# A change to a kernel

A Trainium2 kernel in raw Bass. Each change is traced through the code before it is run; then its result is given, and at the end why.

## The inputs

From the reference program:

~~~python
kernel_name = 'mk_vit_tower_d1_tok_img1024_r4_d382f7'
~~~

The reference program's inputs, by name, type and shape:

~~~text
x: float32 [16, 3, 96, 96]
L0_tok_W: float32 [256, 768]
L0_tok_b: float32 [256]
L0_attn_ln1_w: float32 [256]
L0_attn_ln1_b: float32 [256]
L0_attn_ln2_w: float32 [256]
L0_attn_ln2_b: float32 [256]
L0_attn_att_tmk: float32 [1, 1, 256]
L0_attn_att_tmv: float32 [1, 1, 256]
L0_attn_att_tmr: float32 [1, 1, 256]
L0_attn_time_decay: float32 [256]
L0_attn_time_first: float32 [256]
L0_attn_Wk: float32 [256, 256]
L0_attn_Wv: float32 [256, 256]
L0_attn_Wr: float32 [256, 256]
L0_attn_Wo: float32 [256, 256]
L0_attn_ffn_tmk: float32 [1, 1, 256]
L0_attn_ffn_tmr: float32 [1, 1, 256]
L0_attn_Wkey: float32 [1024, 256]
L0_attn_Wrec: float32 [256, 256]
L0_attn_Wval: float32 [256, 1024]
L0_ffn_w_gate: float32 [768, 256]
L0_ffn_w_up: float32 [768, 256]
L0_ffn_w_down: float32 [256, 768]
~~~

## The kernel

This version passes the check below. Parts that the changes do not touch are left out, as marked.

~~~python
import concourse.bass as bass
from concourse import mybir
from contextlib import ExitStack
P = 128
D = 256
FB = D // P
IMGS, TOK = 16, 36
NT = IMGS * TOK
PATCH = 3 * 16 * 16
PK = PATCH // P
WARM = 5
WARM2 = 10
WARM4, WARM5 = 8, 14
PIECES = 3
CH = 2
CI = IMGS // CH
CT = NT // CH
TP = TOK + 1
PW = CI * TP
HK = 1024 // P
FF = 768
FK = FF // P
QB = 32
NQB = FF * D // P // QB
LN_EPS = 1e-5
NEG = -1e38
RND = 1.5 * 2.0 ** 23
WTOP = 1024.0
QMAX = 32767.0
TINY = 1e-12
VECS = ["L0_tok_b", "L0_attn_ln1_w", "L0_attn_ln1_b", "L0_attn_ln2_w", "L0_attn_ln2_b", "L0_attn_att_tmk",
        "L0_attn_att_tmv", "L0_attn_att_tmr", "L0_attn_time_decay", "L0_attn_time_first", "L0_attn_ffn_tmk",
        "L0_attn_ffn_tmr"]
def build(nc, patches_d, vecs_d, wtok_d, wk_d, wv_d, wr_d, wo_d, wrec_d, wkey_d, wval_d, wgate_d, wup_d,
# ... lines 35 to 37 left out
    ALU = mybir.AluOpType
    ACT = mybir.ActivationFunctionType
    AX = mybir.AxisListType
    ctx = ExitStack()
    with ctx:
        def sb(name, *shape, dtype=fp32):
            return ctx.enter_context(nc.sbuf_tensor(name, list(shape), dtype))
        def sem(name):
            return ctx.enter_context(nc.semaphore(name))
# ... lines 47 to 73 left out
        dev = sb("dev", P, FB, NT)
        sq = sb("sq", P, FB, NT)
        lnr = sb("lnr", P, CH, 2, CT)
# ... lines 77 to 80 left out
        PT = FB * IMGS * TP
        arena = sb("arena", P, 12 * PT)
        def padded(i, n=1):
            return arena[:, i * PT:(i + n) * PT].rearrange("p (b i t) -> p b i t", i=IMGS, t=TP)
# ... lines 85 to 90 left out
        def plain(i):
            return arena[:, i * PT:i * PT + FB * NT].rearrange("p (b t) -> p b t", t=NT)
# ... lines 93 to 96 left out
        tmp = sb("tmp", P, FB, NT)
        def big(i):
            return arena[:, i * FK * NT:(i + 1) * FK * NT].rearrange("p (k t) -> p k t", t=NT)
        gate, up, sig = big(0), big(1), big(2)
        def half(t, n, dtype):
            w = FK * NT // 2
            return t[:, n * w:(n + 1) * w].bitcast(dtype).rearrange("p (k t) -> p k t", t=NT)
        gate_q, sig_q = half(arena, 6, int16), half(arena, 7, uint16)
        up_q, silu_q = half(front, 0, int16), half(front, 1, int16)
        prod_q, prod_hi, prod_lo = half(arena, 6, int16), half(arena, 7, fp16), half(arena, 0, fp16)
# ... lines 107 to 109 left out
        mx = sb("mx", P, 5, FK)
# ... lines 111 to 114 left out
        fac = sb("fac", P, 5)
# ... lines 116 to 118 left out
        ps = ctx.enter_context(nc.psum_tensor("ps", [P, 8, 512], fp32))
# ... lines 120 to 128 left out
        wt_done, wt_hi_ready, wt_lo_ready = sem("wt_done"), sem("wt_hi_ready"), sem("wt_lo_ready")
        (tok_done, mean_done, var_done, k_done, v_done, r_done, o_done, rec_done, key_done, val_done) = (
            sem(n) for n in ("tok_done", "mean_done", "var_done", "k_done", "v_done", "r_done", "o_done",
                             "rec_done", "key_done", "val_done"))
        gate_done, up_done, down_done = sem("gate_done"), sem("up_done"), sem("down_done")
        h_ready, dev_ready, sq_ready, ln_ready, rstd_ready = (
            sem(n) for n in ("h_ready", "dev_ready", "sq_ready", "ln_ready", "rstd_ready"))
        norm_ready, x0_ready, hn_ready, dm_ready, mix_ready = (
            sem(n) for n in ("norm_ready", "x0_ready", "hn_ready", "dm_ready", "mix_ready"))
# ... lines 138 to 146 left out
        x1_ready, hx_ready, relu_ready, hid_ready = (
            sem(n) for n in ("x1_ready", "hx_ready", "relu_ready", "hid_ready"))
        soft_ready, logsig_ready, recsig_ready, gated_ready, h2_ready = (
            sem(n) for n in ("soft_ready", "logsig_ready", "recsig_ready", "gated_ready", "h2_ready"))
        mx_ready, mx1_ready, mxt_done, top_ready, topb_done, scale_step, scale_ready = (
            sem(n) for n in ("mx_ready", "mx1_ready", "mxt_done", "top_ready", "topb_done", "scale_step",
                             "scale_ready"))
        mxsilu_ready = sem("mxsilu_ready")
        xq_ready, xhi_ready, xlo_ready = sem("xq_ready"), sem("xhi_ready"), sem("xlo_ready")
        gate_ready, up_ready = sem("gate_ready"), sem("up_ready")
        gq_ready, sig_ready, sigq_ready, silu_ready = (
            sem(n) for n in ("gq_ready", "sig_ready", "sigq_ready", "silu_ready"))
        tq_ready, uq_ready, prod_ready, oq_ready, ohi_ready, olo_ready, out_sc_ready, out_ready = (
            sem(n) for n in ("tq_ready", "uq_ready", "prod_ready", "oq_ready", "ohi_ready", "olo_ready",
                             "out_sc_ready", "out_ready"))
        def cols(t, c):
            return t[:, :, c * CT:(c + 1) * CT]
        def imgs(t, c, b=None):
            t = cols(t, c) if b is None else t[:, b, c * CT:(c + 1) * CT]
            return t.rearrange("p b (i t) -> p b i t" if b is None else "p (i t) -> p i t", t=TOK)
        def now(t, c, b=None):
            s = slice(c * CI, (c + 1) * CI)
            return t[:, :, s, 1:TP] if b is None else t[:, b, s, 1:TP]
        def before(t, c, b=None):
            s = slice(c * CI, (c + 1) * CI)
            return t[:, :, s, 0:TOK] if b is None else t[:, b, s, 0:TOK]
        def run(t, c, b):
            return t[:, b, c * CI:(c + 1) * CI, :].rearrange("p i t -> p (i t)")
        def bank(n, count=1):
            return ps[:, n, 0:CT] if count == 1 else ps[:, n:n + count, 0:CT]
        def bank_imgs(n):
            return ps[:, n:n + 2, 0:CT].rearrange("p b (i t) -> p b i t", t=TOK)
        def twice(ap):
            return ap.unsqueeze(1).to_broadcast([P, FB, CT])
        TOKB, MEAN1, VAR1 = (0, 2), (4, 5), (6, 7)
        KB, VB, RB = (0, 6), (2, 0), (4, 2)
        WTB = (0, 1, 0, 1, 0, 1, 0, 1, 2)
        OB, MEAN2, VAR2, RECB, KEYB, VALB = (4, 0), (6, 0), (7, 1), (4, 0), (2, 3), (6, 4)
        MEAN3, VAR3 = (6, 2), (7, 3)
        MEAN, VAR = (MEAN1, MEAN2, MEAN3), (VAR1, VAR2, VAR3)
        MXT, TOPB = 6, 7
        block = ctx.enter_context(nc.Block())
        @block.sync
        def _(sp):
            for j in range(PIECES):
                s = slice(j * PK // PIECES, (j + 1) * PK // PIECES)
                sp.dma_start(wtok[:, s, :], wtok_d[:, s, :]).then_inc(dma["in_wtok%d" % j], 16)
                sp.dma_start(patches[:, 0, s, :], patches_d[:, 0, s, :]).then_inc(dma["in_patch0_%d" % j], 16)
            sp.dma_start(patches[:, 1, :, :], patches_d[:, 1, :, :]).then_inc(dma["in_patch1"], 16)
            sp.dma_start(wk[:, :, :], wk_d).then_inc(dma["in_wk"], 16)
            sp.dma_start(wv[:, :, :], wv_d).then_inc(dma["in_wv"], 16)
            sp.dma_start(wr[:, :, :], wr_d).then_inc(dma["in_wr"], 16)
            sp.dma_start(wo[:, :, :], wo_d).then_inc(dma["in_wo"], 16)
            sp.dma_start(wrec[:, :, :], wrec_d).then_inc(dma["in_wrec"], 16)
            sp.dma_start(wkey[:, :, :], wkey_d).then_inc(dma["in_wkey"], 16)
            sp.dma_start(wval[:, :, :], wval_d).then_inc(dma["in_wval"], 16)
            for i, w in enumerate((wgate_d, wup_d, wdown_d)):
                sp.dma_start(ffn_raw[:, i, :], w).then_inc(dma["in_ffn%d" % i], 16)
            for c in range(CH):
                for m in range(FB):
                    sp.wait_ge(out_ready, FB * c + m + 1)
                    sp.dma_start(out_d[:, m, c * CT:(c + 1) * CT], x0[:, m, c * CT:(c + 1) * CT])\
                        .then_inc(dma["stored"], 16)
            sp.wait_ge(dma["stored"], 16 * CH * FB)
        @block.gpsimd
        def _(pool):
# ... lines 213 to 226 left out
            def divide(i):
                w3 = ffn_raw[:, i, :].rearrange("p (n q) -> p n q", q=QB)
                pool.wait_ge(binv_ready, i + 1)
                pool.tensor_tensor(w3, w3, binv[:, i, :].unsqueeze(2).to_broadcast([P, NQB, QB]),
                                   ALU.mult).then_inc(wdiv_ready, 1)
            def rescale(i):
                w3 = ffn_raw[:, i, :].rearrange("p (n q) -> p n q", q=QB)
                pool.wait_ge(wround_ready, i + 1)
                pool.wait_ge(brel_ready, i + 1)
                pool.tensor_tensor(w3, w3, bmax[:, i, :].unsqueeze(2).to_broadcast([P, NQB, QB]),
                                   ALU.mult).then_inc(wq_ready, 1)
            def bonus(c):
                pool.wait_ge(exp23_ready, c + 1)
                pool.wait_ge(v_ready, c + 1)
                pool.tensor_tensor(imgs(tmp, c), now(ex[3], c), imgs(v, c), ALU.mult).then_inc(n2_ready, 1)
            def outer_norm(c):
                pool.wait_ge(rstd_ready, c + 1)
                pool.tensor_tensor(cols(x0, c), cols(dev, c), twice(lnr[:, c, 0, :]), ALU.mult)\
                    .then_inc(x0_ready, 1)
            def bring(c):
                pool.wait_ge(exp01_ready, c + 1)
                pool.wait_ge(v_ready, c + 1)
                pool.tensor_tensor(now(ev, c), now(ex[1], c), imgs(v, c), ALU.mult).then_inc(ev_ready, 1)
            def numerator(c):
                pool.wait_ge(n2_ready, c + 1)
                pool.wait_ge(part_ready, 2 * c + 2)
                pool.tensor_tensor(cols(num, c), cols(num, c), cols(tmp, c), ALU.add).then_inc(num_ready, 1)
            outer_norm(0)
            outer_norm(1)
            bring(0)
            bonus(0)
            numerator(0)
            bring(1)
            bonus(1)
            numerator(1)
            def hx(c):
                pool.wait_ge(x1_ready, c + 1)
                pool.tensor_tensor(cols(h, c), cols(h, c), cols(x0, c), ALU.add).then_inc(hx_ready, 1)
            def squares(c):
                for m in range(HK):
                    pool.wait_ge(relu_ready, HK * c + m + 1)
                    t = hidden[:, m, c * CT:(c + 1) * CT]
                    pool.tensor_tensor(t, t, t, ALU.mult).then_inc(hid_ready, 1)
            hx(0)
            divide(0)
            divide(1)
            rescale(0)
            squares(0)
            rescale(1)
            hx(1)
            divide(2)
            rescale(2)
            squares(1)
            for m in range(FK):
                pool.wait_ge(sig_ready, m + 1)
                pool.tensor_scalar(sig_q[:, m, :], sig[:, m, :], 65536.0, 0.0, ALU.mult, ALU.add)\
                    .then_inc(sigq_ready, 1)
        @block.scalar
        def _(act):
            act.dma_start(vecs[:, :, :], vecs_d).then_inc(dma["in_vecs"], 16)
            act.preload_act_table_set("natural_log_exp_and_others")
            act.wait_ge(dma["in_vecs"], 16)
            act.activation(wneg[:, :], decay, ACT.Exp).then_inc(wneg_ready, 1)
            act.wait_ge(const_ready, 4)
            def embed(c, b):
                act.wait_ge(tok_done, FB * c + b + 1)
                act.activation(h[:, b, c * CT:(c + 1) * CT], bank(TOKB[c] + b), ACT.Identity,
                               bias=tok_b[:, b:b + 1]).then_inc(h_ready, 1)
            def square(n, c):
                act.wait_ge(dev_ready, CH * n + c + 1)
                act.activation(cols(sq, c), cols(dev, c), ACT.Square).then_inc(sq_ready, 1)
            def rstd(n, c):
                act.wait_ge(var_done, CH * n + c + 1)
                t = lnr[:, c, 0, :]
                act.activation(t, bank(VAR[n][c]), ACT.Ln, bias=eps1[:, :]).then_inc(ln_ready, 1)
                if n == 0:
                    act.activation(lnr[:, c, 1, :], bank(VAR[n][c]), ACT.Ln, bias=eps2[:, :],
                                   scale=1.0 + LN_EPS).then_inc(ln_ready, 1)
                    t = lnr[:, c, :, :]
                    act.wait_ge(ln_ready, 2 * (c + 1))
                else:
                    act.wait_ge(ln_ready, 2 * CH + CH * (n - 1) + c + 1)
                act.activation(t, t, ACT.Exp, scale=-0.5).then_inc(rstd_ready, 1)
            def key_out(c):
                act.wait_ge(k_done, c + 1)
                act.activation(now(kp, c), bank_imgs(KB[c]), ACT.Copy).then_inc(kp_ready, 1)
            def value_out(c):
                act.wait_ge(v_done, c + 1)
                act.activation(cols(v, c), bank(VB[c], 2), ACT.Copy).then_inc(v_ready, 1)
            def receptance_out(c):
                act.wait_ge(r_done, c + 1)
                act.activation(cols(ea, c), bank(RB[c], 2), ACT.Abs).then_inc(abs_ready, 1)
                act.wait_ge(abs_ready, c + 1)
                act.activation(cols(ea, c), cols(ea, c), ACT.Exp, scale=-1.0).then_inc(ea_ready, 1)
                act.activation(cols(z, c), bank(RB[c], 2), ACT.Copy).then_inc(z_ready, 1)
            def exps01(c):
                act.wait_ge(arg01_ready, c + 1)
                act.activation(now(ex01, c), now(ex01, c), ACT.Exp).then_inc(exp01_ready, 1)
            def exps23(c):
                act.wait_ge(diff_ready, FB * (c + 1))
                act.activation(now(ex[2], c), now(ex[3], c), ACT.Relu).then_inc(arg2_ready, 1)
                act.wait_ge(arg2_ready, c + 1)
                act.activation(now(ex[3], c), now(ex[3], c), ACT.Relu, scale=-1.0).then_inc(arg3_ready, 1)
                act.wait_ge(arg3_ready, c + 1)
                act.activation(now(ex23, c), now(ex23, c), ACT.Exp, scale=-1.0).then_inc(exp23_ready, 1)
            def lnden(c):
                act.wait_ge(scaled_ready, c + 1)
                act.activation(cols(den, c), cols(den, c), ACT.Ln).then_inc(lnden_ready, 1)
            def quot(c):
                act.wait_ge(logq_ready, c + 1)
                act.activation(cols(den, c), cols(den, c), ACT.Exp).then_inc(quot_ready, 1)
            def weights_out(g0, g1):
                flat = ffn_hi[:, :, :].rearrange("p a b -> p (a b)")
                for g in range(g0, g1):
                    act.wait_ge(wt_done, g + 1)
                    act.activation(flat[:, g * 512:(g + 1) * 512], ps[:, WTB[g], :], ACT.Copy)\
                        .then_inc(wt_hi_ready, 1)
            def soft(c):
                act.wait_ge(rec_done, c + 1)
                act.wait_ge(logq_ready, c + 1)
                act.wait_ge(scaled_ready, c + 1)
                act.activation(cols(z, c), bank(RECB[c], 2), ACT.Copy).then_inc(z_ready, 1)
                act.activation(cols(ea, c), bank(RECB[c], 2), ACT.Abs).then_inc(abs_ready, 1)
                act.wait_ge(abs_ready, CH + c + 1)
                act.activation(cols(ea, c), cols(ea, c), ACT.Exp, scale=-1.0).then_inc(ea_ready, 1)
                act.wait_ge(ea_ready, CH + c + 1)
                act.activation(cols(ea, c), cols(ea, c), ACT.Ln, bias=1.0).then_inc(soft_ready, 1)
            def recsig(c):
                act.wait_ge(logsig_ready, c + 1)
                act.activation(cols(ea, c), cols(ea, c), ACT.Exp).then_inc(recsig_ready, 1)
            def relu(c, m):
                act.wait_ge(key_done, HK * c + m + 1)
                if c == 0 and m == 0:
                    act.wait_ge(tok_done, FB * CH)
                act.activation(hidden[:, m, c * CT:(c + 1) * CT], bank(KEYB[m % 2]), ACT.Relu)\
                    .then_inc(relu_ready, 1)
            embed(0, 0)
            embed(0, 1)
            square(0, 0)
            embed(1, 0)
            rstd(0, 0)
            embed(1, 1)
            square(0, 1)
            key_out(0)
            rstd(0, 1)
            value_out(0)
            exps01(0)
            exps23(0)
            receptance_out(0)
            lnden(0)
            quot(0)
            key_out(1)
            value_out(1)
            exps01(1)
            receptance_out(1)
            exps23(1)
            square(1, 0)
            rstd(1, 0)
            lnden(1)
            quot(1)
            soft(0)
            for m in range(4):
                relu(0, m)
            square(1, 1)
            recsig(0)
            relu(0, 4)
            relu(0, 5)
            rstd(1, 1)
            relu(0, 6)
            relu(0, 7)
            soft(1)
# ... lines 398 to 412 left out
            act.preload_act_table_set("sigmoid_and_others")
            def evacuate(dst, i, done, ready, m):
                for c in range(CH):
                    act.wait_ge(done, CH * m + c + 1)
                    act.activation(dst[:, m, c * CT:(c + 1) * CT], bank((CH * m + c) % 6), ACT.Copy,
                                   scale=wrow[:, i, m:m + 1]).then_inc(ready, 1)
            def to_int(dst, src, i, m, ready):
                act.activation(dst[:, m, :], src[:, m, :], ACT.Copy, scale=fac[:, i:i + 1]).then_inc(ready, 1)
            act.wait_ge(wrow_ready, 3 * 2)
            for m in range(FK):
                evacuate(gate, 0, gate_done, gate_ready, m)
            act.wait_ge(scale_ready, 2)
            for m in range(FK):
                to_int(gate_q, gate, 1, m, gq_ready)
                evacuate(up, 1, up_done, up_ready, m)
                act.wait_ge(gq_ready, m + 1)
                act.activation(sig[:, m, :], gate_q[:, m, :], ACT.Sigmoid, scale=sc[:, 1:2])\
                    .then_inc(sig_ready, 1)
            act.wait_ge(scale_ready, 3)
            for m in range(FK):
                to_int(up_q, up, 2, m, uq_ready)
            act.wait_ge(scale_ready, 4)
            for m in range(FK):
                to_int(silu_q, sig, 3, m, tq_ready)
            weights_out(6, 9)
            act.wait_ge(scale_ready, 5)
            for m in range(FK):
                to_int(prod_q, up, 4, m, oq_ready)
        @block.vector
        def _(dve):
            def round_weights(i):
                dve.wait_ge(dma["in_ffn%d" % i], 16)
                w3 = ffn_raw[:, i, :].rearrange("p (n q) -> p n q", q=QB)
                dve.tensor_reduce(bmax[:, i, :], w3, AX.X, ALU.max, apply_absolute_value=True)\
                    .then_inc(bmax_ready, 1)
                dve.wait_ge(bmax_ready, i + 1)
                dve.tensor_scalar(bmax[:, i, :], bmax[:, i, :], 1.0 / 7.0, TINY, ALU.mult, ALU.max)\
                    .then_inc(bscale_ready, 1)
                dve.wait_ge(bscale_ready, i + 1)
                dve.reciprocal(binv[:, i, :], bmax[:, i, :]).then_inc(binv_ready, 1)
            def row_scales(i):
                blocks = FK if i < 2 else FB
                s3 = bmax[:, i, :].rearrange("p (m n) -> p m n", m=blocks)
                dve.tensor_reduce(wrow[:, i, 0:blocks], s3, AX.X, ALU.max).then_inc(wrow_ready, 1)
                dve.wait_ge(wrow_ready, 2 * i + 1)
                dve.reciprocal(wrinv[:, i, 0:blocks], wrow[:, i, 0:blocks]).then_inc(wrinv_ready, 1)
# ... lines 459 to 462 left out
                dve.tensor_scalar(wrow[:, i, 0:blocks], wrow[:, i, 0:blocks], 1.0 / WTOP, None, ALU.mult)\
                    .then_inc(wrow_ready, 1)
            def weights_low(g0, g1):
                flat, low = (t[:, :, :].rearrange("p a b -> p (a b)") for t in (ffn_hi, ffn_lo))
                for g in range(g0, g1):
                    s = slice(g * 512, (g + 1) * 512)
                    dve.wait_ge(wt_hi_ready, g + 1)
                    dve.tensor_tensor(low[:, s], ps[:, WTB[g], :], flat[:, s], ALU.subtract)\
                        .then_inc(wt_lo_ready, 1)
            def round_weights2(i):
                dve.wait_ge(wdiv_ready, i + 1)
                dve.tensor_scalar(ffn_raw[:, i, :], ffn_raw[:, i, :], RND, RND, ALU.add, ALU.subtract)\
                    .then_inc(wround_ready, 1)
            def deviation(n, c):
                src = x0 if n == 1 else h
                dve.wait_ge(mean_done, CH * n + c + 1)
                dve.tensor_tensor(cols(dev, c), cols(src, c), twice(bank(MEAN[n][c])), ALU.subtract)\
                    .then_inc(dev_ready, 1)
            def normalise(n, c):
                dve.wait_ge(rstd_ready, CH * n + c + 1)
                dst = tmp if n == 0 else dev
                dve.tensor_tensor(cols(dst, c), cols(dev, c), twice(lnr[:, c, 1 if n == 0 else 0, :]), ALU.mult)\
                    .then_inc(norm_ready, 1)
            def affine(n, c):
                dve.wait_ge(norm_ready, CH * n + c + 1)
                for b in range(FB):
                    w, o = ((ln1_w, ln1_b), (ln2_w, ln2_b))[n]
                    dve.tensor_scalar(now(hn, c, b), imgs(tmp if n == 0 else dev, c, b), w[:, b:b + 1], o[:, b:b + 1],
                                      ALU.mult, ALU.add).then_inc(hn_ready, 1)
            def shift(n, c):
                dve.wait_ge(hn_ready, FB * (CH * n + c + 1))
                if n == 1:
                    dve.wait_ge(rw_ready, c + 1)
                dve.tensor_tensor(imgs(dm, c), now(hn, c), before(hn, c), ALU.subtract).then_inc(dm_ready, 1)
            def mix(n, c, j):
                dve.wait_ge(dm_ready, CH * n + c + 1)
                dst, m = (((xk, tmk), (xv, tmv), (xr, tmr)) if n == 0 else ((xr, ftmr), (xk, ftmk)))[j]
                for b in range(FB):
                    dve.scalar_tensor_tensor(imgs(dst, c, b), imgs(dm, c, b), m[:, b:b + 1],
                                             before(hn, c, b), ALU.mult, ALU.add).then_inc(mix_ready, 1)
            def maxima(c):
                dve.wait_ge(kp_ready, c + 1)
                for b in range(FB):
                    dve.tensor_tensor_scan(run(pp, c, b), wseg[:, b, :, :].rearrange("p i t -> p (i t)"),
                                           run(kp, c, b), NEG, ALU.add, ALU.max).then_inc(pp_ready, 1)
            def exponents(c):
                dve.wait_ge(pp_ready, FB * (c + 1))
                for b in range(FB):
                    dve.scalar_tensor_tensor(now(ex[0], c, b), before(pp, c, b), wneg[:, b:b + 1],
                                             now(pp, c, b), ALU.add, ALU.subtract)
                dve.tensor_tensor(now(ex[1], c), now(kp, c), now(pp, c), ALU.subtract).then_inc(arg01_ready, 1)
            def bonus_exponents(c):
                for b in range(FB):
                    dve.scalar_tensor_tensor(now(ex[3], c, b), now(kp, c, b), first[:, b:b + 1],
                                             before(pp, c, b), ALU.add, ALU.subtract).then_inc(diff_ready, 1)
            def weight_state(c):
                dve.wait_ge(exp01_ready, c + 1)
                for b in range(FB):
                    dve.tensor_tensor_scan(run(bb, c, b), run(ex[0], c, b), run(ex[1], c, b), 0.0,
                                           ALU.mult, ALU.add).then_inc(state_ready, 1)
            def value_state(c):
                dve.wait_ge(ev_ready, c + 1)
                for b in range(FB):
                    dve.tensor_tensor_scan(run(aa, c, b), run(ex[0], c, b), run(ev, c, b), 0.0,
                                           ALU.mult, ALU.add).then_inc(state_ready, 1)
            def fraction(c):
                dve.wait_ge(exp23_ready, c + 1)
                dve.wait_ge(state_ready, 2 * FB * (c + 1))
                dve.tensor_tensor(imgs(den, c), now(ex[2], c), before(bb, c), ALU.mult).then_inc(part_ready, 1)
                dve.tensor_tensor(imgs(num, c), now(ex[2], c), before(aa, c), ALU.mult).then_inc(part_ready, 1)
                dve.wait_ge(part_ready, 2 * c + 1)
                dve.tensor_tensor(imgs(den, c), imgs(den, c), now(ex[3], c), ALU.add).then_inc(frac_ready, 1)
                dve.wait_ge(frac_ready, c + 1)
                dve.wait_ge(ea_ready, c + 1)
                dve.scalar_tensor_tensor(cols(den, c), cols(ea, c), 1.0, cols(den, c), ALU.add, ALU.mult)\
                    .then_inc(scaled_ready, 1)
            def logq(c):
                dve.wait_ge(lnden_ready, c + 1)
                dve.wait_ge(z_ready, c + 1)
                dve.scalar_tensor_tensor(cols(den, c), cols(z, c), 0.0, cols(den, c), ALU.min, ALU.subtract)\
                    .then_inc(logq_ready, 1)
            def rwkv(c):
                dve.wait_ge(quot_ready, c + 1)
                dve.wait_ge(num_ready, c + 1)
                dve.tensor_tensor(cols(xk, c), cols(num, c), cols(den, c), ALU.mult).then_inc(rw_ready, 1)
            def residual(c):
                dve.wait_ge(o_done, c + 1)
                dve.tensor_tensor(cols(x0, c), cols(x0, c), bank(OB[c], 2), ALU.add).then_inc(x1_ready, 1)
            def logsig(c):
                dve.wait_ge(soft_ready, c + 1)
                dve.scalar_tensor_tensor(cols(ea, c), cols(z, c), 0.0, cols(ea, c), ALU.min, ALU.subtract)\
                    .then_inc(logsig_ready, 1)
            def channel_out(c):
                dve.wait_ge(recsig_ready, c + 1)
                dve.wait_ge(hx_ready, c + 1)
                s = slice(c * CT, (c + 1) * CT)
                for b in range(FB):
                    dve.wait_ge(val_done, FB * c + b + 1)
                    dve.tensor_tensor(xv[:, b, s], ea[:, b, s], bank(VALB[c] + b), ALU.mult)\
                        .then_inc(gated_ready, 1)
                    dve.wait_ge(gated_ready, FB * c + b + 1)
                    dve.tensor_tensor(h[:, b, s], h[:, b, s], xv[:, b, s], ALU.add).then_inc(h2_ready, 1)
            dve.wait_ge(wneg_ready, 1)
            dve.tensor_scalar(wneg[:, :], wneg[:, :], -1.0, None, ALU.mult).then_inc(wneg_ready, 1)
            dve.wait_ge(wneg_ready, 2)
            dve.memset(wseg[:, :, :, 1:TP], 0.0).then_inc(wseg_ready, 1)
# ... lines 569 to 573 left out
            deviation(0, 0)
            normalise(0, 0)
            dve.wait_ge(const_ready, 10)
            affine(0, 0)
            shift(0, 0)
            mix(0, 0, 0)
            deviation(0, 1)
            mix(0, 0, 1)
            mix(0, 0, 2)
            maxima(0)
            exponents(0)
            bonus_exponents(0)
            normalise(0, 1)
            weight_state(0)
            affine(0, 1)
            value_state(0)
            fraction(0)
            shift(0, 1)
            logq(0)
            mix(0, 1, 0)
            rwkv(0)
            mix(0, 1, 1)
            mix(0, 1, 2)
            maxima(1)
            exponents(1)
            residual(0)
            bonus_exponents(1)
            deviation(1, 0)
            weight_state(1)
            value_state(1)
            fraction(1)
            normalise(1, 0)
            affine(1, 0)
            shift(1, 0)
            mix(1, 0, 0)
            mix(1, 0, 1)
            logq(1)
            rwkv(1)
            round_weights(0)
            logsig(0)
            round_weights(1)
            row_scales(0)
            residual(1)
            round_weights2(0)
            deviation(1, 1)
            row_scales(1)
            round_weights2(1)
            normalise(1, 1)
            affine(1, 1)
# ... lines 623 to 631 left out
            normalise(2, 0)
            dve.wait_ge(norm_ready, 2 * CH + 1)
            dve.tensor_reduce(mx[:, 0, 0:1], cols(dev, 0), AX.XY, ALU.max, apply_absolute_value=True)\
                .then_inc(mx_ready, 1)
# ... lines 636 to 639 left out
            normalise(2, 1)
            dve.wait_ge(norm_ready, 2 * CH + 2)
            dve.tensor_reduce(mx[:, 0, 1:2], cols(dev, 1), AX.XY, ALU.max, apply_absolute_value=True)\
                .then_inc(mx_ready, 1)
            def reduce_max(i, count, ready, seen):
                dve.wait_ge(ready, seen)
                dve.tensor_reduce(mx1[:, i:i + 1], mx[:, i, 0:count], AX.X, ALU.max).then_inc(mx1_ready, 1)
            def core_max(i):
                dve.wait_ge(mxt_done, i + 1)
                dve.tensor_reduce(top[0:1, i:i + 1], ps[0:1, MXT, 0:P], AX.X, ALU.max).then_inc(top_ready, 1)
            steps = [0]
            def small(ins):
                steps[0] += 1
                ins.then_inc(scale_step, 1)
                dve.wait_ge(scale_step, steps[0])
            def scale(i, one):
                dve.wait_ge(topb_done, i + 1)
                if one is None:
                    small(dve.tensor_scalar(sc[:, i:i + 1], ps[:, TOPB, 0:1], 1.0 / QMAX, TINY, ALU.mult, ALU.max))
                    dve.reciprocal(fac[:, i:i + 1], sc[:, i:i + 1]).then_inc(scale_ready, 1)
                    return
                small(dve.tensor_scalar(sc[:, i:i + 1], ps[:, TOPB, 0:1], one[1], TINY, ALU.mult, ALU.max))
                small(dve.reciprocal(isc[:, i:i + 1], sc[:, i:i + 1]))
                dve.tensor_scalar(fac[:, i:i + 1], isc[:, i:i + 1], one[0], None, ALU.mult).then_inc(scale_ready, 1)
            def worth(i, a, b):
                small(dve.tensor_scalar(raw[:, i:i + 1], a, b, None, ALU.mult))
                small(dve.tensor_scalar(unit[:, i:i + 1], raw[:, i:i + 1], 1.0 / QMAX, None, ALU.mult))
                return raw[:, i:i + 1], unit[:, i:i + 1]
            reduce_max(0, CH, mx_ready, CH)
            weights_low(4, 6)
            core_max(0)
            scale(0, None)
            dve.wait_ge(scale_ready, 1)
            for c in range(CH):
                dve.tensor_scalar(cols(x_q, c), cols(dev, c), fac[:, 0:1], None, ALU.mult).then_inc(xq_ready, 1)
                dve.wait_ge(xq_ready, c + 1)
                dve.tensor_copy(cols(x_hi, c), cols(x_q, c)).then_inc(xhi_ready, 1)
                dve.wait_ge(xhi_ready, c + 1)
                dve.tensor_tensor(cols(x_lo, c), cols(x_q, c), cols(x_hi, c), ALU.subtract).then_inc(xlo_ready, 1)
            for m in range(FK):
                dve.wait_ge(gate_ready, CH * (m + 1))
                dve.tensor_reduce(mx[:, 1, m:m + 1], gate[:, m, :], AX.X, ALU.max, apply_absolute_value=True)\
                    .then_inc(mx_ready, 1)
            by_x = worth(1, sc[:, 0:1], 1.0)
            reduce_max(1, FK, mx_ready, CH + FK)
            core_max(1)
            scale(1, by_x)
            by_silu = worth(3, sc[:, 1:2], 1.0 / 65536.0)
            for m in range(FK + 3):
                if m < FK:
                    dve.wait_ge(up_ready, CH * (m + 1))
                    dve.tensor_reduce(mx[:, 2, m:m + 1], up[:, m, :], AX.X, ALU.max, apply_absolute_value=True)\
                        .then_inc(mx_ready, 1)
                if m == FK - 1:
                    reduce_max(2, FK, mx_ready, CH + 2 * FK)
                j = m - 1
                if 0 <= j < FK:
                    dve.wait_ge(sigq_ready, j + 1)
                    dve.tensor_tensor(sig[:, j, :], sig_q[:, j, :], gate_q[:, j, :], ALU.mult)\
                        .then_inc(silu_ready, 1)
                if m == FK - 1:
                    core_max(2)
                j = m - 2
                if 0 <= j < FK:
                    dve.wait_ge(silu_ready, j + 1)
                    dve.tensor_reduce(mx[:, 3, j:j + 1], sig[:, j, :], AX.X, ALU.max, apply_absolute_value=True)\
                        .then_inc(mxsilu_ready, 1)
                if m == FK - 1:
                    scale(2, by_x)
            reduce_max(3, FK, mxsilu_ready, FK)
            core_max(3)
            scale(3, by_silu)
            for m in range(FK + 1):
                if m < FK:
                    dve.wait_ge(uq_ready, m + 1)
                    dve.wait_ge(tq_ready, m + 1)
                    dve.tensor_tensor(up[:, m, :], silu_q[:, m, :], up_q[:, m, :], ALU.mult).then_inc(prod_ready, 1)
                if m == 0:
                    by_prod = worth(4, sc[:, 2:3], sc[:, 3:4])
                else:
                    dve.wait_ge(prod_ready, m)
                    dve.tensor_reduce(mx[:, 4, m - 1:m], up[:, m - 1, :], AX.X, ALU.max,
                                      apply_absolute_value=True).then_inc(mx_ready, 1)
            reduce_max(4, FK, mx_ready, CH + 3 * FK)
            weights_low(6, 7)
            core_max(4)
            weights_low(7, 8)
            scale(4, by_prod)
            dve.tensor_scalar(out_sc[:, :], wrow[:, 2, 0:FB], sc[:, 4:5], None, ALU.mult).then_inc(out_sc_ready, 1)
            weights_low(8, 9)
            for m in range(FK):
                dve.wait_ge(oq_ready, m + 1)
                dve.tensor_copy(prod_hi[:, m, :], prod_q[:, m, :]).then_inc(ohi_ready, 1)
                dve.wait_ge(ohi_ready, m + 1)
                dve.tensor_tensor(prod_lo[:, m, :], prod_q[:, m, :], prod_hi[:, m, :], ALU.subtract)\
                    .then_inc(olo_ready, 1)
            dve.wait_ge(out_sc_ready, 1)
            for c in range(CH):
                for m in range(FB):
                    dve.wait_ge(down_done, FB * c + m + 1)
                    s = slice(c * CT, (c + 1) * CT)
                    dve.scalar_tensor_tensor(x0[:, m, s], bank(FB * c + m), out_sc[:, m:m + 1], h[:, m, s],
                                             ALU.mult, ALU.add).then_inc(out_ready, 1)
        @block.tensor
        def _(pe):
            def product(dst, w, src, m, c, blocks, rhs=None):
                for k in range(blocks):
                    r = src[:, k, c * CT:(c + 1) * CT] if rhs is None else rhs(k)
                    last = pe.matmul(dst, w[:, k, m * P:(m + 1) * P], r, start=(k == 0), stop=(k == blocks - 1))
                return last
# ... lines 750 to 759 left out
            def embed(c, m, k0, k1):
# ... lines 761 to 765 left out
                if k1 == PK:
                    last.then_inc(tok_done, 1)
            def spread(dst, src, c):
                for k in range(FB):
                    last = pe.matmul(dst, mean_w[:, :], src[:, k, c * CT:(c + 1) * CT], start=(k == 0),
                                     stop=(k == FB - 1))
                return last
            def project(w, src, banks, done, c):
                for m in range(FB):
                    last = product(bank(banks[c] + m), w, src, m, c, FB)
                last.then_inc(done, 1)
            def key_head(c):
                if c == 0:
                    pe.wait_ge(dma["in_wk"], 16)
                    pe.wait_ge(h_ready, FB * CH)
                else:
                    pe.wait_ge(ln_ready, 2 * CH)
                pe.wait_ge(mix_ready, 3 * FB * c + FB)
                project(wk, xk, KB, k_done, c)
            def value_head(c):
                if c == 0:
                    pe.wait_ge(dma["in_wv"], 16)
                else:
                    pe.wait_ge(kp_ready, 1)
                pe.wait_ge(mix_ready, 3 * FB * c + 2 * FB)
                project(wv, xv, VB, v_done, c)
            def receptance_head(c):
                if c == 0:
                    pe.wait_ge(dma["in_wr"], 16)
                    pe.wait_ge(dev_ready, CH)
                else:
                    pe.wait_ge(v_ready, 1)
                pe.wait_ge(mix_ready, 3 * FB * (c + 1))
                project(wr, xr, RB, r_done, c)
            def weights(g0, g1):
                for g in range(g0, g1):
                    i = g // 3
                    pe.wait_ge(wq_ready, i + 1)
                    if g == 0:
                        pe.wait_ge(ident_ready, 1)
                        pe.wait_ge(z_ready, 2 * CH)
                        pe.wait_ge(abs_ready, 2 * CH)
                    if 2 <= g < 8:
                        pe.wait_ge(wt_lo_ready, g - 1)
                    kb, mb = (FB, FK) if i < 2 else (FK, FB)
                    for j in range(4):
                        k, m = divmod(4 * (g % 3) + j, mb)
                        last = pe.transpose(ps[:, WTB[g], j * P:(j + 1) * P],
                                            ffn_raw[:, i, (m * kb + k) * P:(m * kb + k + 1) * P], ident[:, :])
                    last.then_inc(wt_done, 1)
            def wkv_out(c):
                if c == 0:
                    pe.wait_ge(dma["in_wo"], 16)
                    pe.wait_ge(z_ready, 1)
                    pe.wait_ge(abs_ready, 1)
                else:
                    pe.wait_ge(v_ready, CH)
                pe.wait_ge(rw_ready, c + 1)
                project(wo, xk, OB, o_done, c)
            def warm(count, b):
                for _ in range(count):
                    pe.matmul(ps[:, b, 0:P], mean_w[:, :], mean_w[:, :], start=True, stop=True)
            def mean1(c):
                pe.wait_ge(h_ready, FB * (c + 1))
                spread(bank(MEAN1[c]), h, c).then_inc(mean_done, 1)
            def var1(c):
                pe.wait_ge(sq_ready, c + 1)
                spread(bank(VAR1[c]), sq, c).then_inc(var_done, 1)
            pe.wait_ge(const_ready, 1)
            warm(WARM, 7)
            embed_first()
            mean1(0)
            embed(1, 0, 0, 4)
            var1(0)
            embed(1, 0, 4, PK)
            embed(1, 1, 0, PK)
            mean1(1)
            key_head(0)
            var1(1)
            value_head(0)
            receptance_head(0)
            key_head(1)
            wkv_out(0)
            value_head(1)
            def mean2(c):
                pe.wait_ge(x1_ready, c + 1)
                if c == 0:
                    pe.wait_ge(kp_ready, CH)
                spread(bank(MEAN2[c]), x0, c).then_inc(mean_done, 1)
            def var2(c):
                pe.wait_ge(sq_ready, CH + c + 1)
                spread(bank(VAR2[c]), sq, c).then_inc(var_done, 1)
            def receptance(c):
                if c == 0:
                    pe.wait_ge(dma["in_wrec"], 16)
                else:
                    pe.wait_ge(dev_ready, CH + 2)
                    pe.wait_ge(ln_ready, 3 * CH)
                pe.wait_ge(mix_ready, 3 * FB * CH + 2 * FB * c + FB)
                project(wrec, xr, RECB, rec_done, c)
# ... lines 866 to 876 left out
            def values(c):
                if c == 0:
                    pe.wait_ge(dma["in_wval"], 16)
                    pe.wait_ge(dev_ready, CH + 1)
                    pe.wait_ge(ln_ready, 2 * CH + 1)
                else:
                    pe.wait_ge(z_ready, CH + 1)
# ... lines 884 to 891 left out
            def mean3(c):
                pe.wait_ge(h2_ready, FB * (c + 1))
                if c == 1:
                    pe.wait_ge(relu_ready, HK * CH)
                spread(bank(MEAN3[c]), h, c).then_inc(mean_done, 1)
            def var3(c):
                pe.wait_ge(sq_ready, 2 * CH + c + 1)
                spread(bank(VAR3[c]), sq, c).then_inc(var_done, 1)
# ... lines 900 to 925 left out
            def spread_max(i):
                pe.wait_ge(mx1_ready, i + 1)
                if i == 0:
                    pe.wait_ge(dev_ready, 3 * CH)
                    pe.wait_ge(ln_ready, 4 * CH)
                    pe.wait_ge(const_ready, 2)
                else:
                    pe.wait_ge(scale_ready, i)
                pe.transpose(ps[0:1, MXT, 0:P], mx1[:, i:i + 1], ident[:, :]).then_inc(mxt_done, 1)
                pe.wait_ge(top_ready, i + 1)
                pe.matmul(ps[:, TOPB, 0:1], ones_row[0:1, :], top[0:1, i:i + 1], start=True, stop=True)\
                    .then_inc(topb_done, 1)
            def split_product(dst, w, hi, lo, k, m, c, start, stop):
                ws, cs = slice(m * P, (m + 1) * P), slice(c * CT, (c + 1) * CT)
                pe.matmul(dst, w[0][:, k, ws], hi[:, k, cs], start=start, stop=False)
                pe.matmul(dst, w[0][:, k, ws], lo[:, k, cs], start=False, stop=False)
                return pe.matmul(dst, w[1][:, k, ws], hi[:, k, cs], start=False, stop=stop)
            def expand(w, done, ready, before_ready):
                for m in range(FK):
                    for c in range(CH):
# ... lines 946 to 948 left out
                        if n >= 6:
                            pe.wait_ge(ready, n - 5)
                        if m == 0 and w is wgate:
                            pe.wait_ge(xlo_ready, c + 1)
                        for k in range(FB):
                            last = split_product(bank(n % 6), w, x_hi, x_lo, k, m, c, k == 0, k == FB - 1)
                        last.then_inc(done, 1)
            spread_max(0)
            warm(WARM4, 5)
            pe.wait_ge(wt_lo_ready, 6)
            expand(wgate, gate_done, gate_ready, None)
            spread_max(1)
            expand(wup, up_done, up_ready, gate_ready)
            spread_max(2)
            pe.wait_ge(up_ready, CH * FK)
            weights(6, 9)
            spread_max(3)
            pe.wait_ge(prod_ready, FK - 3)
            warm(WARM5, 5)
            spread_max(4)
            warm(WARM4, 5)
            pe.wait_ge(wt_lo_ready, 9)
            for c in range(CH):
                for k in range(FK):
                    pe.wait_ge(olo_ready, k + 1)
                    for m in range(FB):
                        last = split_product(bank(FB * c + m), wdown, prod_hi, prod_lo, k, m, c, k == 0, k == FK - 1)
                        if k == FK - 1:
                            last.then_inc(down_done, 1)
def kernel(**inputs):
    import numpy as np
    import concourse.bacc as bacc
    from concourse.bass_utils import run_bass_kernel_spmd
    def inner(w):
        return w.reshape(-1, P, w.shape[1]).transpose(1, 0, 2)
    def outer(w):
        return w.reshape(-1, P, w.shape[1]).transpose(1, 0, 2).reshape(P, -1)
    g = {n: np.asarray(a) for n, a in inputs.items()}
# ... lines 987 to 999 left out
    for name, a in arrays.items():
        feeds[name + "_dram"] = np.ascontiguousarray(a)
        args.append(nc.dram_tensor(name + "_dram", a.shape, mybir.dt.float32, kind="ExternalInput").ap())
    out = nc.dram_tensor("out_dram", (P, FB, NT), mybir.dt.float32, kind="ExternalOutput").ap()
# ... lines 1004 to 1008 left out
~~~

## The check

Each version is built for the chip and then run in the instruction-level simulator with its race detector on. The run must end, and the outputs must be finite and agree with the reference within bounds. A version can fail by a data race, a semaphore race, a deadlock, NaN or inf, wrong values, a read of memory that it has not written, or a refusal by the build. The simulator fills memory that was never written with NaN and refuses most reads of bytes that still belong to an earlier tile.

## Change 1, to the kernel above

~~~diff
--- before.py
+++ after.py
@@ -8,7 +8,8 @@
 NT = IMGS * TOK
 PATCH = 3 * 16 * 16
 PK = PATCH // P
-WARM = 5
+WARM = 9
+WARM1 = 8
 WARM2 = 10
 WARM4, WARM5 = 8, 14
 PIECES = 3
@@ -156,6 +157,7 @@
         gate_ready, up_ready = sem("gate_ready"), sem("up_ready")
         gq_ready, sig_ready, sigq_ready, silu_ready = (
             sem(n) for n in ("gq_ready", "sig_ready", "sigq_ready", "silu_ready"))
+        uq_odd_ready, tq_odd_ready, oq0_ready = sem("uq_odd_ready"), sem("tq_odd_ready"), sem("oq0_ready")
         tq_ready, uq_ready, prod_ready, oq_ready, ohi_ready, olo_ready, out_sc_ready, out_ready = (
             sem(n) for n in ("tq_ready", "uq_ready", "prod_ready", "oq_ready", "ohi_ready", "olo_ready",
                              "out_sc_ready", "out_ready"))
@@ -243,6 +245,11 @@
                 pool.wait_ge(rstd_ready, c + 1)
                 pool.tensor_tensor(cols(x0, c), cols(dev, c), twice(lnr[:, c, 0, :]), ALU.mult)\
                     .then_inc(x0_ready, 1)
+            def inner_norm(c):
+                pool.wait_ge(norm_ready, c)
+                pool.wait_ge(rstd_ready, c + 1)
+                pool.tensor_tensor(cols(tmp, c), cols(dev, c), twice(lnr[:, c, 1, :]), ALU.mult)\
+                    .then_inc(norm_ready, 1)
             def bring(c):
                 pool.wait_ge(exp01_ready, c + 1)
                 pool.wait_ge(v_ready, c + 1)
@@ -252,10 +259,11 @@
                 pool.wait_ge(part_ready, 2 * c + 2)
                 pool.tensor_tensor(cols(num, c), cols(num, c), cols(tmp, c), ALU.add).then_inc(num_ready, 1)
             outer_norm(0)
-            outer_norm(1)
+            inner_norm(1)
             bring(0)
             bonus(0)
             numerator(0)
+            outer_norm(1)
             bring(1)
             bonus(1)
             numerator(1)
@@ -277,10 +285,21 @@
             divide(2)
             rescale(2)
             squares(1)
-            for m in range(FK):
-                pool.wait_ge(sig_ready, m + 1)
-                pool.tensor_scalar(sig_q[:, m, :], sig[:, m, :], 65536.0, 0.0, ALU.mult, ALU.add)\
-                    .then_inc(sigq_ready, 1)
+            def to_int(dst, src, i, m, ready):
+                pool.wait_ge(scale_ready, i + 1)
+                pool.tensor_scalar(dst[:, m, :], src[:, m, :], fac[:, i:i + 1], 0.0, ALU.mult, ALU.add)\
+                    .then_inc(ready, 1)
+            for m in range(FK + 1):
+                if m < FK:
+                    to_int(gate_q, gate, 1, m, gq_ready)
+                if m:
+                    pool.wait_ge(sig_ready, m)
+                    pool.tensor_scalar(sig_q[:, m - 1, :], sig[:, m - 1, :], 65536.0, 0.0, ALU.mult, ALU.add)\
+                        .then_inc(sigq_ready, 1)
+            for m in range(1, FK, 2):
+                to_int(up_q, up, 2, m, uq_odd_ready)
+            for m in range(1, FK, 2):
+                to_int(silu_q, sig, 3, m, tq_odd_ready)
         @block.scalar
         def _(act):
             act.dma_start(vecs[:, :, :], vecs_d).then_inc(dma["in_vecs"], 16)
@@ -373,15 +392,15 @@
             exps01(0)
             exps23(0)
             receptance_out(0)
+            key_out(1)
             lnden(0)
             quot(0)
-            key_out(1)
             value_out(1)
             exps01(1)
-            receptance_out(1)
-            exps23(1)
             square(1, 0)
             rstd(1, 0)
+            exps23(1)
+            receptance_out(1)
             lnden(1)
             quot(1)
             soft(0)
@@ -423,20 +442,19 @@
                 evacuate(gate, 0, gate_done, gate_ready, m)
             act.wait_ge(scale_ready, 2)
             for m in range(FK):
-                to_int(gate_q, gate, 1, m, gq_ready)
                 evacuate(up, 1, up_done, up_ready, m)
                 act.wait_ge(gq_ready, m + 1)
                 act.activation(sig[:, m, :], gate_q[:, m, :], ACT.Sigmoid, scale=sc[:, 1:2])\
                     .then_inc(sig_ready, 1)
             act.wait_ge(scale_ready, 3)
-            for m in range(FK):
+            for m in range(0, FK, 2):
                 to_int(up_q, up, 2, m, uq_ready)
             act.wait_ge(scale_ready, 4)
-            for m in range(FK):
+            for m in range(0, FK, 2):
                 to_int(silu_q, sig, 3, m, tq_ready)
             weights_out(6, 9)
             act.wait_ge(scale_ready, 5)
-            for m in range(FK):
+            for m in range(1, FK):
                 to_int(prod_q, up, 4, m, oq_ready)
         @block.vector
         def _(dve):
@@ -547,6 +565,7 @@
                 dve.tensor_tensor(cols(xk, c), cols(num, c), cols(den, c), ALU.mult).then_inc(rw_ready, 1)
             def residual(c):
                 dve.wait_ge(o_done, c + 1)
+                dve.wait_ge(x0_ready, c + 1)
                 dve.tensor_tensor(cols(x0, c), cols(x0, c), bank(OB[c], 2), ALU.add).then_inc(x1_ready, 1)
             def logsig(c):
                 dve.wait_ge(soft_ready, c + 1)
@@ -583,17 +602,16 @@
             maxima(0)
             exponents(0)
             bonus_exponents(0)
-            normalise(0, 1)
+            affine(0, 1)
             weight_state(0)
-            affine(0, 1)
+            shift(0, 1)
             value_state(0)
+            mix(0, 1, 0)
             fraction(0)
-            shift(0, 1)
+            mix(0, 1, 1)
             logq(0)
-            mix(0, 1, 0)
+            mix(0, 1, 2)
             rwkv(0)
-            mix(0, 1, 1)
-            mix(0, 1, 2)
             maxima(1)
             exponents(1)
             residual(0)
@@ -601,12 +619,12 @@
             deviation(1, 0)
             weight_state(1)
             value_state(1)
-            fraction(1)
             normalise(1, 0)
             affine(1, 0)
             shift(1, 0)
             mix(1, 0, 0)
             mix(1, 0, 1)
+            fraction(1)
             logq(1)
             rwkv(1)
             round_weights(0)
@@ -666,8 +684,9 @@
                 small(dve.tensor_scalar(unit[:, i:i + 1], raw[:, i:i + 1], 1.0 / QMAX, None, ALU.mult))
                 return raw[:, i:i + 1], unit[:, i:i + 1]
             reduce_max(0, CH, mx_ready, CH)
-            weights_low(4, 6)
+            weights_low(4, 5)
             core_max(0)
+            weights_low(5, 6)
             scale(0, None)
             dve.wait_ge(scale_ready, 1)
             for c in range(CH):
@@ -685,25 +704,24 @@
             core_max(1)
             scale(1, by_x)
             by_silu = worth(3, sc[:, 1:2], 1.0 / 65536.0)
-            for m in range(FK + 3):
+            for m in range(FK + 1):
                 if m < FK:
                     dve.wait_ge(up_ready, CH * (m + 1))
                     dve.tensor_reduce(mx[:, 2, m:m + 1], up[:, m, :], AX.X, ALU.max, apply_absolute_value=True)\
                         .then_inc(mx_ready, 1)
                 if m == FK - 1:
                     reduce_max(2, FK, mx_ready, CH + 2 * FK)
-                j = m - 1
-                if 0 <= j < FK:
-                    dve.wait_ge(sigq_ready, j + 1)
-                    dve.tensor_tensor(sig[:, j, :], sig_q[:, j, :], gate_q[:, j, :], ALU.mult)\
-                        .then_inc(silu_ready, 1)
+                if m:
+                    dve.wait_ge(silu_ready, m)
+                    dve.tensor_reduce(mx[:, 3, m - 1:m], sig[:, m - 1, :], AX.X, ALU.max,
+                                      apply_absolute_value=True).then_inc(mxsilu_ready, 1)
                 if m == FK - 1:
                     core_max(2)
-                j = m - 2
-                if 0 <= j < FK:
-                    dve.wait_ge(silu_ready, j + 1)
-                    dve.tensor_reduce(mx[:, 3, j:j + 1], sig[:, j, :], AX.X, ALU.max, apply_absolute_value=True)\
-                        .then_inc(mxsilu_ready, 1)
+                if m < FK:
+                    dve.wait_ge(sigq_ready, m + 1)
+                    dve.wait_ge(gq_ready, m + 1)
+                    dve.tensor_tensor(sig[:, m, :], sig_q[:, m, :], gate_q[:, m, :], ALU.mult)\
+                        .then_inc(silu_ready, 1)
                 if m == FK - 1:
                     scale(2, by_x)
             reduce_max(3, FK, mxsilu_ready, FK)
@@ -711,8 +729,8 @@
             scale(3, by_silu)
             for m in range(FK + 1):
                 if m < FK:
-                    dve.wait_ge(uq_ready, m + 1)
-                    dve.wait_ge(tq_ready, m + 1)
+                    dve.wait_ge(uq_odd_ready if m % 2 else uq_ready, m // 2 + 1)
+                    dve.wait_ge(tq_odd_ready if m % 2 else tq_ready, m // 2 + 1)
                     dve.tensor_tensor(up[:, m, :], silu_q[:, m, :], up_q[:, m, :], ALU.mult).then_inc(prod_ready, 1)
                 if m == 0:
                     by_prod = worth(4, sc[:, 2:3], sc[:, 3:4])
@@ -726,13 +744,19 @@
             weights_low(7, 8)
             scale(4, by_prod)
             dve.tensor_scalar(out_sc[:, :], wrow[:, 2, 0:FB], sc[:, 4:5], None, ALU.mult).then_inc(out_sc_ready, 1)
-            weights_low(8, 9)
+            dve.wait_ge(scale_ready, 5)
+            dve.tensor_scalar(prod_q[:, 0, :], up[:, 0, :], fac[:, 4:5], None, ALU.mult).then_inc(oq0_ready, 1)
             for m in range(FK):
-                dve.wait_ge(oq_ready, m + 1)
+                if m == 0:
+                    dve.wait_ge(oq0_ready, 1)
+                else:
+                    dve.wait_ge(oq_ready, m)
                 dve.tensor_copy(prod_hi[:, m, :], prod_q[:, m, :]).then_inc(ohi_ready, 1)
                 dve.wait_ge(ohi_ready, m + 1)
                 dve.tensor_tensor(prod_lo[:, m, :], prod_q[:, m, :], prod_hi[:, m, :], ALU.subtract)\
                     .then_inc(olo_ready, 1)
+                if m == 0:
+                    weights_low(8, 9)
             dve.wait_ge(out_sc_ready, 1)
             for c in range(CH):
                 for m in range(FB):
@@ -844,9 +868,11 @@
             var1(1)
             value_head(0)
             receptance_head(0)
+            pe.wait_ge(ln_ready, 2)
+            warm(WARM1, 6)
             key_head(1)
+            value_head(1)
             wkv_out(0)
-            value_head(1)
             def mean2(c):
                 pe.wait_ge(x1_ready, c + 1)
                 if c == 0:
@@ -963,14 +989,14 @@
             pe.wait_ge(up_ready, CH * FK)
             weights(6, 9)
             spread_max(3)
-            pe.wait_ge(prod_ready, FK - 3)
+            pe.wait_ge(prod_ready, FK - 2)
             warm(WARM5, 5)
             spread_max(4)
             warm(WARM4, 5)
-            pe.wait_ge(wt_lo_ready, 9)
             for c in range(CH):
                 for k in range(FK):
                     pe.wait_ge(olo_ready, k + 1)
+                    pe.wait_ge(wt_lo_ready, 7 + 3 * k // FK)
                     for m in range(FB):
                         last = split_product(bank(FB * c + m), wdown, prod_hi, prod_lo, k, m, c, k == 0, k == FK - 1)
                         if k == FK - 1:
~~~

### Trace

1. Hunks in order.
- WARM 5→9 and new WARM1=8: `mean_w` matmuls, banks 7 and 6.
- New semaphores `uq_odd_ready`, `tq_odd_ready`, `oq0_ready`.
- Pool: `inner_norm(1)` writes `tmp` half 1 and increments `norm_ready`; `outer_norm(1)` moves after `numerator(0)`. Pool takes over `gate_q` and the odd blocks of `up_q` and `silu_q`.
- ACT: `key_out(1)` moves earlier; `square/rstd(1,0)` precede `exps23(1)` and `receptance_out(1)`; conversions shrink.
- DVE: `residual` waits `x0_ready`; chunk 1 mixing is interleaved with chunk 0; `fraction(1)` moves later; `weights_low` is split; the silu loop is reshaped; `prod_q[:,0]` is made on DVE.
- PE: warm on bank 6; `value_head(1)` precedes `wkv_out(0)`; `wt_lo_ready` is waited in thirds.

2. Can two engines confuse `norm_ready`? `normalise(0,0)` gives 1. `inner_norm(1)` waits `norm_ready` ≥ 1 and gives 2. `affine(0,1)` waits 2, and only later does DVE issue `normalise(1,0)`, giving 3. `affine(1,0)` waits 3. The increments are chained. Its inputs are covered too: `rstd_ready` 2 follows `square(0,1)`, which waited `dev_ready` 2.

3. Is `outer_norm(1)` now too late for its inputs or its reader? It reads `dev` half 1 and `lnr[:,1,0]`. `residual(1)` waits `x0_ready` 2; `deviation(1,1)` follows through `mean_done`, and `rstd(1,1)` through var. Neither overwrites early. For chunk 0, `residual(0)` waits `x0_ready` 1. `bonus(1)` overwrites `tmp` half 1 only after `exp23_ready` 2, which needs `bonus_exponents(1)`, issued after `shift(0,1)` waited for the affine results.

4. Warm on bank 6: `var1(0)` wrote it, and ACT reads it with two Ln instructions. `pe.wait_ge(ln_ready, 2)` covers exactly those, since chunk 1's Ln comes later on ACT. `key_head(1)` rewrites bank 6 on PE in program order after `ln_ready` 4. WARM on bank 7 precedes `var1(1)` on the same engine.

5. Deadlock in the first half? `key_out(1)` needs `k_done` 2, hence `mix_ready` 8. DVE reaches `mix(0,1,0)` after `value_state(0)`, which needs `ev_ready` 1. Pool gives that after `inner_norm(1)`, whose `rstd_ready` 2 comes before `value_out(0)` on ACT. Then `fraction(0)` needs `exp23_ready` 1 and `ea_ready` 1, both issued on ACT before `key_out(1)`. `value_head(1)` needs `mix_ready` 10, from `mix(0,1,1)` after `fraction(0)`. It writes banks 0,1 after `kp_ready` 1. `wkv_out(0)` on banks 4,5 waits `z_ready` and `abs_ready` 1. No cycle.

6. Second chunk: DVE runs `residual(0)`, `deviation(1,0)`, `weight_state(1)`, `value_state(1)`, then `normalise(1,0)` at `rstd_ready` 3. ACT has `exps01(1)` before `square(1,0)`, so `exp01_ready` 2 arrives. Pool's `bring(1)` follows `numerator(0)` and `outer_norm(1)`, neither depending on `fraction(1)`. `exps23(1)` needs `diff_ready` 4, already issued. `mean2(0)` writes bank 6 after `kp_ready` 2. `fraction(1)` waits `exp23_ready` 2 and `ea_ready` 2 as ACT produces them.

7. Do the moved DVE writes destroy live data? `mix(1,0,1)` writes `xk` half 0 after `o_done` 1, waited in `residual(0)`. `mix(1,0,0)` writes `xr` half 0 after `ea_ready` 1, which follows `r_done` 1. `shift(1,0)` keeps its `rw_ready` 1 wait. The halves are disjoint within one view. The arena assignments are left out, so cross-view aliasing is not settled here.

8. `receptance_out(1)` reads banks 2,3 and now follows `rstd(1,0)`. Keys also use 2,3, so an old implicit ordering may have vanished. The opening waits of keys are left out; `wkv_out` and `weights` do state `z_ready` and `abs_ready` waits explicitly. No printed line shows a fault.

9. Gate phase. Pool's `to_int(gate_q,...)` waits `scale_ready` 2, which DVE gives only after all 12 `gate_ready`. For m=0 Pool increments `gq_ready` to 1; ACT evacuates up, then Sigmoid gives `sig_ready` 1. Pool m=1 converts block 1, then `sig_q` block 0. At m=6 it converts only `sig_q` block 5. DVE waits `sigq_ready` and `gq_ready` m+1 before overwriting `sig`. At m=1 it waits `silu_ready` 1, already issued at m=0; at m=5 it reduces silu 4 and makes silu 5; m=6 reduces block 5. `mxsilu_ready` reaches 6, and `mx_ready` reaches 14 before `reduce_max(2)`.

10. Regions in fp32 columns: gate 0–3456, up to 6912, sig to 10368, `gate_q` to 12096, `sig_q` to 13824, inside the arena's 12*1184=14208. Pool operands are all SBUF. 16-bit output from Pool `tensor_scalar` was already used for `sig_q`; `fac` is a [P,1] operand.

11. Odd and even split: ACT makes m=0,2,4, counts 1,2,3; Pool m=1,3,5, counts 1,2,3. DVE waits m//2+1 on the matching one: m=5 waits odd 3. Pool waits `scale_ready` 3 and 4, following all maxima of up and silu. The product overwrites `up[:,m]` only after its `up_q` conversion.

12. `prod_q`: DVE writes block 0 after `scale_ready` 5 and waits `oq0_ready`. ACT makes 1..5, and DVE waits `oq_ready` m, last 5. The old `gate_q` readers ended before the silu maxima. `prod_lo` over gate follows `gq_ready` 6.

13. Down product: transposed groups hold k 0,1 (g=6), 2,3 (g=7), 4,5 (g=8). The wait 7+3*k//6 gives 7,7,8,8,9,9, so every weight tile exists. Bank 1 at k=0 is the worry: `weights_low(7,8)` reads it, yet the wait is only 7. `pe.wait_ge(olo_ready, 1)` closes it: that increment is from a DVE instruction after `weights_low(7,8)`, and the skill page on PSUM says VectorE's queue is strict FIFO. ACT's reads preceded it via `wt_hi_ready` 8. Bank 2 is read for g=8; PE touches it only at c=1, after `wt_lo_ready` 9.

14. `weights_low(8,9)` needs `wt_hi_ready` 9; ACT issues that before its `scale_ready` 5 wait. `weights_low(5,6)` after `core_max(0)` needs a transpose from `spread_max(0)`, which waits nothing from `wt_lo_ready`. No cycle.

15. Forecast: no fault found in printed lines. The riskiest new access is the early write of bank 1 by the down product, closed by `pe.wait_ge(olo_ready, k + 1)`. Residual risk is bank 2,3 reuse in keys and arena aliasing. The version should pass.

Verdict before the run: it passes the check (chance of passing: 81 in 100).

### Result

The version passed the check.

## Why change 1 passed

A near version failed with a data race:

~~~text
PsumBankConflict: PSUM bank conflict (core 0): Activation READ(ps) and the earlier PE WRITE(ps) both use PSUM bank 7, partitions 0-31, and nothing orders them: the earlier instruction is PE instruction #55 and engine Activation is only synchronized with PE instructions through #45.
Prior Instruction I-958 :  PE Matmult out=[dt.float32@ps_set+3584:[[4096, 128], [1, 128]]] in=[dt.float32@mean_w_set:[[128, 128], [1, 128]], dt.float32@mean_w_set:[[128, 128], [1, 128]]] start_tensor_calc=True stop_tensor_calc=True tile_size=(128, 128) tile_position=(0, 0) 
[cut]
~~~

From that version to this one:

~~~diff
--- before.py
+++ after.py
@@ -869,5 +869,6 @@
             value_head(0)
             receptance_head(0)
-            warm(WARM1, 7)
+            pe.wait_ge(ln_ready, 2)
+            warm(WARM1, 6)
             key_head(1)
             value_head(1)
~~~

The fragile place is the new warm-up after `receptance_head(0)`: its result is unused, but it still writes PSUM. At that point `var1(1)` has written bank 7 (`VAR1` is `(6, 7)`), and `rstd(0, 1)` on ACT may still have to read it with two Ln instructions. PE waits on nothing those reads signal until `key_head(1)` waits `ln_ready` 4.

The near version ran `warm(WARM1, 7)`. Its message names the write: a matmul with `mean_w` as both operands into offset 3584 = 7 × 512, against an Activation read of bank 7. The matmul is likely one of these warm-ups and the reader likely a Ln of `rstd(0, 1)`; the message names neither call. The rule comes from the message, and the Trainium skill's PSUM page agrees: two engines on one bank and quadrant must be ordered.

Here the write goes to bank 6, whose readers are the two Ln instructions of `rstd(0, 0)`. `pe.wait_ge(ln_ready, 2)` counts both. They are also ordered indirectly: `mix_ready` needs `normalise(0, 0)`, which waits `rstd_ready` 1, whose Exp waited `ln_ready` 2. So `warm(WARM1, 6)` matters most; that wait alone on bank 7 would not cover chunk 1 (not run). `key_head(1)` later overwrites bank 6 from PE.

On a chip. No chip run of this version is shown, and a pass in the simulator leaves that open.

The trace in hindsight. The forecast was right. Step 4 decided it: it named the two Ln readers of bank 6 and the wait of 2 that covers them. It did not add that `mix_ready` already implies that wait. Step 15 ranked bank 1 of the down product as riskier; its order also holds, through `olo_ready`. The figures 3456, 14208, `mx_ready` 14, `mix_ready` 8 and 10, and the waits 7,7,8,8,9,9 all recount.

Steps 7 and 8 rested on left-out lines: arena aliasing and the opening waits of `keys`. The pass settles both doubts for the simulator only.

To carry over. When a dummy warm-up matmul is added between real ones, look up the last result in its PSUM bank and check that PE has waited, directly or through a chain, for every read of that result; a count that covers one chunk's bank need not cover the other's.
